# A change to a kernel

A Trainium2 kernel in raw Bass. Each change is traced through the code before it is run; then its result is given, and at the end why.

## The inputs

The reference program's inputs, by name, type and shape:

~~~text
x: float32 [8, 256, 1024]
itok_B_0_2: int32 [8]
itok_B_0_23: int32 [8]
L0_cond_W: float32 [1024, 1024]
L0_cond_lora_A: float32 [5, 1024, 32]
L0_cond_lora_B_w: float32 [1024, 32]
L1_cond_W: float32 [1024, 1024]
L1_cond_b: float32 [1024]
L1_cond_lora_As: float32 [32, 1024, 16]
L1_cond_lora_Bs: float32 [32, 16, 1024]
~~~

## The kernel

This version passes the check below. Parts that the changes do not touch are left out, as marked.

~~~python
from contextlib import ExitStack
import concourse.bass as bass
from concourse import mybir
ACT = mybir.ActivationFunctionType
ALU = mybir.AluOpType
F32 = mybir.dt.float32
F32R = mybir.dt.float32r
T = 512
NK = 8
NO = 8
R = 32
NB = 6
NRAW = 3
LOAD_RATE = 245.0
WARM = 9
S0, S1 = 16.0 / 32.0, 32.0 / 16.0
PASSES = ((0, 0), (0, 1), (1, 0))
ORDER = (("A11", "B11"), ("A12", "B21"), ("S1", "T1"), ("S4", "B22"), ("S2", "T2"), ("S3", "T3"), ("A22", "T4"))
class Token:
    def __init__(self):
        self.sem = self.value = self.end = None
        self.due = 1e9
        self.made = False
class Job:
    def __init__(self, lane, waits, emit, token, took):
        self.lane, self.waits, self.emit, self.token, self.took = lane, waits, emit, token, took
        self.due = 1e9
        self.kb = 0
class Plan:
    def __init__(self):
        self.jobs = []
    def put(self, lane, waits, emit, token, took):
        for t in waits:
            assert t.made
        token.made = True
        self.jobs.append(Job(lane, list(waits), emit, token, took))
    def rehearse(self, first_matmul):
        now = first_matmul
# ... lines 39 to 51 left out
        order = {n: [] for n in lanes}
        waiting = {n: list(j) for n, j in lanes.items()}
        def ready(job):
            if any(t.end is None for t in job.waits):
                return None
            return max([0.0] + [t.end for t in job.waits])
        while at_pe < len(tensor) or any(waiting.values()):
            best = None
            for n in waiting:
                found = [(max(free[n], r), j.due, i, j) for i, j in enumerate(waiting[n]) for r in [ready(j)] if r is not None]
                if found:
                    soonest = min(f[0] for f in found)
# ... lines 64 to 84 left out
        return order, tensor
def wait_all(eng, waits, done):
    for t in waits:
        if done.get(t.sem, 0) < t.value:
            done[t.sem] = t.value
            eng.wait_ge(t.sem, t.value)
def bass_blocks(nc, x, labels, w0, a0, b0, w1, bias, a1, b1, out):
    ctx = ExitStack()
    with ctx:
        def sb(name, shape, dt, where=None):
            return (where or ctx).enter_context(nc.sbuf_tensor(name, shape, dt))
        def sem(name):
            return ctx.enter_context(nc.semaphore(name))
        wb = {n: sb("w_" + n, [128, 4, 512], F32) for n in ("A11", "A12", "A21", "B11", "B12", "B21", "B22")}
        bstk_home = ExitStack()
        wb["A22"] = sb("w_A22", [128, 4, 512], F32, bstk_home)
        bstk_home.close()
        bstk = [sb(f"bstk{n}", [128, 1024], F32R) for n in range(2)]
        mb = {n: sb("m_" + n, [128, 4, 512], F32) for n in ("11", "12", "21", "22")}
        small = ExitStack()
        a1s = [sb(f"a1{j}", [128, NK, 128], F32R, small) for j in "hl"]
        a1raw = sb("a1raw", [128, 8, NK, 16], F32, small)
        b0s = sb("b0s", [128, NK, 4, R], F32R, small)
        ct = [sb(f"ct{j}", [128, 512], F32R, small) for j in "hl"]
        b0raw = sb("b0raw", [128, NK, R], F32, small)
        small.close()
        keep = {n: sb("keep_" + n, [128, 4, 512], F32) for n in ("w", "s1", "s5")}
        ar = [[sb(f"ar{h}{j}", [128, 4, 4, 128], F32R) for j in "hl"] for h in range(2)]
        br = [sb(f"br{j}", [128, NB, 512], F32R) for j in "hl"]
        side = [sb(f"side{j}", [128, 2, 512], F32R) for j in "hl"]
        astk = sb("astk", [128, 2, NK, 128], F32R)
        ctile = sb("ctile", [128, NK, 128], F32)
        fsrc = sb("fsrc", [128, 128], F32R)
        fstk = sb("fstk", [128, 2, 128], F32R)
        dstk = sb("dstk", [128, 1024], F32R)
        temps = ExitStack()
        dtmp = [sb(f"dtmp{n}", [R, 512], F32, temps) for n in range(3)]
        temps.close()
        pstk = [[sb(f"pstk{n}{l}", [128, T], F32R) for l in range(2)] for n in range(2)]
        raw = [sb(f"raw{n}", [128, 512], F32) for n in range(NRAW)]
        ones = sb("ones", [128, 128], F32)
        eye = sb("eye", [128, 128], F32)
        eye_r = sb("eye_r", [128, 128], F32R)
        bias_t = sb("bias_t", [128, NO], F32)
        label_t = sb("label_t", [1, 16], mybir.dt.int32)
        ps = [ctx.enter_context(nc.psum_tensor(f"ps{i}", [128, 512], F32)) for i in range(8)]
        s_pe, s_act, s_dve, s_pool = sem("s_pe"), sem("s_act"), sem("s_dve"), sem("s_pool")
        s_tile = {(n, k): sem(f"s_{n}{k}") for n in wb for k in range(4)}
        s_keep = {(n, k): sem(f"s_{n}{k}") for n in keep for k in range(4)}
        s_raw = [sem(f"s_raw{n}") for n in range(NRAW)]
        s_a1, s_b0, s_lab, s_bias = sem("s_a1"), sem("s_b0"), sem("s_lab"), sem("s_bias")
        counts, tokens, label = {}, {}, {}
        plan = Plan()
        def tk(*name):
            return tokens.setdefault(name, Token())
        def alias(name, other):
            tokens[name] = tk(*other)
        def act(waits, emit, token, took):
            plan.put("act", waits, emit, token, took)
        def dve(waits, emit, token, took):
            plan.put("dve", waits, emit, token, took)
        def pool(waits, emit, token, took):
            plan.put("pool", waits, emit, token, took)
        def transfer(waits, pairs, s, token, kb, numbers=(), top=0, count=1):
            def emit(eng):
                for i in numbers:
                    if i not in label:
                        label[i] = eng.value_load(label_t[:, i:i + 1], min_val=0, max_val=top)
                for dst, src in pairs():
                    eng.dma_start(dst, src).then_inc(s, 16)
            plan.put("sp", list(waits) + ([tk("labels")] if numbers else []), emit, token, 0.45 * count)
            plan.jobs[-1].kb = kb
            counts[s] = counts.get(s, 0) + 16 * count
            token.sem, token.value = s, counts[s]
        bank_free = {}
        def pe(out_ap, lhs, rhs, start, waits=(), name=None):
            n = 1
            for s in rhs.shape[1:]:
                n *= s
            plan.put("pe", waits, (out_ap, lhs, rhs, start), tk(*name) if name else Token(), max(n / 2400 + 0.0133, 0.107))
            plan.jobs[-1].named = bool(name)
        def take(bank):
            return bank_free.pop(bank, [])
        tk("warm").made, tk("warm").end = True, 4.0
        dve([], lambda e: e.memset(fstk[:, :, :].bitcast(F32), 0.0), tk("fzero"), 0.3)
        dve([], lambda e: e.memset(ones[:, :], 1.0), tk("ones"), 0.2)
        pool([tk("ones")], lambda e: e.affine_select(
            eye[:, :], ones[:, :], [[-1, 128]], ALU.is_equal, 0.0, base=0, channel_multiplier=1), tk("eye"), 0.4)
        act([tk("eye")], lambda e: e.activation(eye_r[:, :], eye[:, :], ACT.Copy), tk("eye_r"), 0.3)
        dve([], lambda e: e.memset(astk[:, :, :, 64:128].bitcast(F32), 0.0), tk("zero"), 0.9)
        transfer([], lambda: [(label_t[:, :], labels)], s_lab, tk("labels"), 1)
        plan.jobs[-1].due = 3.0
        transfer([], lambda: [(bias_t[:, :], bias)], s_bias, tk("bias"), 4)
        where = {}
        def split(waits, spare, src, hi, lo, h, l, wide=1, scale=1.0):
            act(waits + spare, lambda e: e.activation(hi, src, ACT.Copy, scale=scale), h, 0.2 + 0.43 * wide)
            dve([h], lambda e: e.tensor_tensor(lo, src, hi.bitcast(F32), ALU.subtract), l, 0.15 + 0.54 * wide)
        def same(name, ks):
            for k in ks[1:]:
                alias(name + (k,), name + (ks[0],))
            return tk(*name, ks[0])
        def split_a(n, ks):
            stage, name = n // 7, ORDER[n % 7][0]
            part = slice(ks[0], ks[-1] + 1)
            src = where[stage, name][:, part, :].rearrange("p k (o c) -> p o k c", o=4)
            spare = [] if n < 2 else [tk("ct", 0, 0)] if n == 2 else [tk("P", n - 2, 3)]
            hi, lo = (ar[n % 2][j][:, :, part, :] for j in range(2))
            split([tk("f", stage, name, k) for k in ks], spare, src, hi, lo, same(("A", 0, n), ks), same(("A", 1, n), ks), len(ks))
        def slot(n, k):
            return (4 * n + k) % NB
        def split_b(n, ks):
            stage, name = n // 7, ORDER[n % 7][1]
            src = where[stage, name][:, ks[0]:ks[-1] + 1, :]
            used = [4 * n + k - NB for k in ks]
            spare = [tk("Bk", m // 4, m % 4) for m in used if m >= 0]
            hi, lo = (br[j][:, slot(n, ks[0]):slot(n, ks[-1]) + 1, :] for j in range(2))
            split([tk("f", stage, name, k) for k in ks], spare, src, hi, lo, same(("B", 0, n), ks), same(("B", 1, n), ks), len(ks))
        def b_tile(n, k, j):
            return br[j][:, slot(n, k), :]
        PAIRS = ((0, 1), (2, 3))
        def split_operands(n, groups=PAIRS):
            for ks in groups:
                split_b(n, ks)
                split_a(n, ks)
        def combine(stage, name, one, other, op, place, spare, groups=PAIRS):
            where[stage, name] = place
            for ks in groups:
                part = slice(ks[0], ks[-1] + 1)
                ins = [where[stage, b][:, part, :] for b in (one, other)]
                dve([tk("f", stage, b, k) for b in (one, other) for k in ks] + [t for k in ks for t in spare(k)],
                    lambda e, part=part, ins=ins: e.tensor_tensor(place[:, part, :], ins[0], ins[1], op),
                    same(("f", stage, name), ks), 0.15 + 0.54 * len(ks))
        def side_tiles(stage, name, ks, spare):
            src = where[stage, name][:, ks[0]:ks[-1] + 1, :]
            hi, lo = (side[j][:, :, :] for j in range(2))
            split([tk("f", stage, name, k) for k in ks], spare, src, hi, lo, same(("side", 0, stage), ks), same(("side", 1, stage), ks), len(ks))
        def xbank(stage, i):
            return 4 * (stage % 2) + i
        def ybank(stage, i):
            return 4 - 4 * (stage % 2) + i
        def bank_of(n, i):
            stage, p = n // 7, n % 7
            if p in (0, 4, 5, 6):
                return xbank(stage, i)
            turn = (0, 1, 0, 1) if stage == 0 else (1, 3, 1, 3) if p == 2 else (0, 1, 3, 0)
            return ybank(stage, turn[i])
        def step(n, i, k, end=None):
            p, bank = n % 7, bank_of(n, i)
            for a, b in PASSES:
                begins = k == 0 and (a, b) == (0, 0)
                waits = [tk("A", a, n, k), tk("B", b, n, k)]
                if begins:
                    waits = (take(bank) if p < 4 else [tk("kept", n - 4 if p == 4 else n - 1, i)]) + waits
                last_one = (a, b) == (1, 0)
                name = end if last_one and end else ("Bk", n, k) if last_one and i == 3 and n else None
                pe(ps[bank][:, :], ar[n % 2][a][:, i, k, :], b_tile(n, k, b), begins and p < 4, waits, name)
        def tile(n, i, keep_it=False):
            for k in range(4):
                step(n, i, k, ("P", n, i) if k == 3 else None)
            if i == 3:
                alias(("Bk", n, 3), ("P", n, 3))
            if keep_it:
                kept(n, i, tk("P", n, i))
        def store(stage, block, i, c, a, done, cols):
            transfer([done], lambda: [(out[2 * (stage - 1) + c, 4 * a + i][:, cols], keep[block][:, i, cols])], s_keep[block, i],
                     tk("stored", stage, block, i, c, a), 256)
        def kept(n, i, done, half=None):
            stage, p, bank = n // 7, n % 7, bank_of(n, i)
            cols = slice(0, 512) if half is None else slice(256 * half, 256 * half + 256)
            z = ps[bank][:, cols]
            token = tk("kept", n, i) if half is None else tk("kept", n, i, half)
            s1, s5, w = (where[b, stage][:, i, cols] for b in ("s1", "s5", "w"))
            def add(waits, dst, other, a):
                if stage == 0:
                    dve(waits, lambda e: e.tensor_tensor(dst, z, other, ALU.add), token, 0.72)
                else:
                    dve(waits + [tk("bias")], lambda e: e.scalar_tensor_tensor(
                        out=dst, in0=z, scalar=bias_t[:, 4 * a + i:4 * a + i + 1], in1=other, op0=ALU.add, op1=ALU.add), token, 0.76)
            def matrix(name):
                for s in (1, 2):
                    tokens["f", s, name, i] = token
            if p == 0:
                spare = {0: [], 1: [tk("tr", 1)], 2: [tk("stored", 1, "s1", i, 0, 1)] if stage == 2 else []}[stage]
                act([done] + spare, lambda e: e.activation(s1, z, ACT.Copy), token, 0.65)
            elif p == 1:
                add([done, tk("kept", n - 1, i)], s1, s1, 0)
                bank_free[bank] = [token]
                if stage == 0:
                    matrix("A11")
                else:
                    store(stage, "s1", i, 0, 0, token, cols)
            elif p == 2:
                spare = {0: [], 1: [tk("tr", 1)], 2: [tk("stored", 1, "s5", i, 1, 1)] if stage == 2 else []}[stage]
                act([done] + spare, lambda e: e.activation(s5, z, ACT.Copy), token, 0.65)
                bank_free[bank] = [token]
            elif p == 3:
                used = [tk("B", 1, n - 1, i), tk("f", stage, "T2", i)]
                dve([done, tk("kept", n - 1, i)] + used, lambda e: e.tensor_tensor(w, z, s5, ALU.add), token, 0.72)
                bank_free[bank] = [token]
            elif p == 4:
                add([done, tk("kept", n - 1, i)], w, w, 0)
                if stage == 0:
                    matrix("A21")
                else:
                    store(stage, "w", i, 1, 0, token, cols)
            elif p == 5:
                add([done] + ([tk("s5b", stage, i)] if stage else [tk("kept", n - 2, i)]), s5, s5, 1)
                if stage == 0:
                    matrix("A22")
                else:
                    store(stage, "s5", i, 1, 1, token, cols)
            else:
                if stage == 0:
                    act([done], lambda e: e.activation(mb["21"][:, i, :], z, ACT.Copy), token, 0.65)
                    matrix("A12")
                else:
                    act([done, tk("bias"), tk("stored", stage, "s1", i, 0, 0)], lambda e: e.activation(
                        s1, z, ACT.Identity, bias=bias_t[:, 4 + i:5 + i]), token, 0.7)
                    store(stage, "s1", i, 0, 1, token, cols)
                bank_free[bank] = [token]
# ... lines 305 to 309 left out
        def sum_s1(stage):
            place = where[stage, "A21"]
            combine(stage, "S1", "A21", "A22", ALU.add, place, lambda k: [])
        def sum_s2_s4(stage):
            if stage == 0:
                old2, old4 = (lambda k: [tk("A", 1, 0, k)]), (lambda k: [tk("A", 1, 1, k)])
            else:
                old2 = lambda k: [tk("A", 1, 4, k), tk("f", 0, "S3", k), tk("f", 0, "S4", k)]
                old4 = lambda k: [tk("A", 1, 3, k)]
            combine(stage, "S2", "S1", "A11", ALU.subtract, wb["A11"], old2)
            combine(stage, "S4", "A12", "S2", ALU.subtract, wb["A12"], old4)
        def sum_s3(stage):
            old = (lambda k: [tk("A", 1, 2, k), tk("f", 0, "S2", k)]) if stage == 0 else (lambda k: [tk("A", 1, 5, k)])
            combine(stage, "S3", "A22", "S2", ALU.subtract, wb["A21"], old)
        def sum_t1(stage, groups=PAIRS):
            old = {0: lambda k: [], 1: lambda k: [tk("tr", 1)], 2: lambda k: [tk("stored", 1, "w", k, 1, 0)]}[stage]
            combine(stage, "T1", "B12", "B11", ALU.subtract, where["w", stage], old, groups)
        def sum_t2(stage):
            old = (lambda k: [tk("side", 1, stage, k)]) if stage else (lambda k: [])
            combine(stage, "T2", "B22", "T1", ALU.subtract, where[stage, "B12"], old)
        def sum_t3(stage):
            combine(stage, "T3", "T2", "B11", ALU.subtract, where[stage, "B11"], lambda k: [tk("B", 1, 7 * stage, k)])
        def sum_t4(stage):
            combine(stage, "T4", "B21", "T2", ALU.subtract, where[stage, "B21"], lambda k: [tk("B", 1, 7 * stage + 1, k)])
        def load_w(name, k):
            a, b = int(name[1]) - 1, int(name[2]) - 1
            src = w0[4 * b + k, a] if name[0] == "A" else w1[4 * a + k, b]
            where[0, name] = wb[name]
            diag = name in ("A11", "A22", "B11", "B22")
            loaded = tk("loaded", name, k) if diag else tk("f", 0, name, k)
            transfer([], lambda: [(wb[name][:, k, :], src)], s_tile[name, k], loaded, 256)
            if diag:
                block = wb[name][:, k, 128 * k:128 * k + 128]
                dve([loaded, tk("eye")], lambda e: e.tensor_tensor(block, block, eye[:, :], ALU.add), tk("f", 0, name, k), 0.3)
# ... lines 344 to 356 left out
        def a1_part(h):
            return [a1s[j][:, 4 * h:4 * h + 4, :].rearrange("p k (s r) -> p s k r", s=8) for j in range(2)]
# ... lines 359 to 370 left out
        def down(bank, n, h, start, end, more=()):
            for k in range(4):
                for j in range(2):
                    first = k == 0 and j == 0
                    name = end if (k, j) == (3, 1) else ("Bk", n, k) if n == 0 and j == 1 else None
                    pe(ps[bank][:, :], b0s[:, 4 * h + k, :, :].rearrange("p q r -> p (q r)"), b_tile(n, k, j), first and start,
                       (take(bank) if first and start else list(more) if first else []) + [tk("b0l"), tk("B", j, n, k)], name)
        def across(bank, h, moving, marks, start, ks, end):
            rows = 4 * (h > 0)
            for k in ks:
                for a, b in PASSES:
                    first = k == 0 and (a, b) == (0, 0)
                    pe(ps[bank][:, :], a1s[a][:, rows + k, :], moving(k, b), first and start,
                       (take(bank) if first and start else []) + [tk("a1", a, h)] + marks(k, b),
                       end if k == ks[-1] and (a, b) == (1, 0) else None)
        def left_ring(n):
            return (lambda k, j: ar[n % 2][j][:, :, k, :]), (lambda k, j: [tk("A", j, n, k)])
        def rows_sum(bank, done, cols, dst, name, spare):
            act([done] + spare, lambda e: e.activation(dtmp[0][:, cols], ps[bank][R:2 * R, cols], ACT.Copy), tk("t", *name), 0.6)
            dve([tk("t", *name)], lambda e: e.tensor_tensor(dst, ps[bank][0:R, cols], dtmp[0][:, cols], ALU.add), tk("sum", *name), 0.7)
        def four_rows(src, dst, ready, name):
            for q in (0, 1, 3):
                act([ready], lambda e, q=q: e.activation(dst[q * R:(q + 1) * R, :], src, ACT.Copy, scale=S0), tk("four", q, *name), 0.65)
            dve([tk("four", 0, *name)], lambda e: e.scalar_tensor_tensor(
                out=dst[2 * R:3 * R, :], in0=src, scalar=S0, in1=dst[0:R, :].bitcast(F32), op0=ALU.mult, op1=ALU.subtract), tk("four", 2, *name), 0.7)
        def four_done(*name):
            return [tk("four", q, *name) for q in range(4)]
        def ct_split(bank, done, half):
            spare = [tk("tr", 0)] if half else []
            act([done] + spare, lambda e: e.activation(ct[0][:, :], ps[bank][:, :], ACT.Copy), tk("ct_h", half), 0.65)
            dve([tk("ct_h", half)], lambda e: e.tensor_tensor(ct[1][:, :], ps[bank][:, :], ct[0][:, :].bitcast(F32), ALU.subtract), tk("ct_l", half), 0.72)
            bank_free[bank] = [tk("ct_l", half)]
        def ct_turn(bank, half):
            for i in range(4):
                for j in range(2):
                    pe(ps[bank][:, 128 * i:128 * i + 128], ct[j][:, 128 * i:128 * i + 128], eye_r[:, :], j == 0,
                       (take(bank) if i == 0 and j == 0 else []) + [tk("ct_h", half), tk("ct_l", half), tk("eye_r")],
                       ("tr", half) if (i, j) == (3, 1) else None)
            act([tk("tr", half)], lambda e: e.activation(
                ctile[:, 4 * half:4 * half + 4, :], ps[bank][:, :].rearrange("p (k r) -> p k r", k=4), ACT.Copy), tk("ctile", half), 0.65)
            bank_free[bank] = [tk("ctile", half)]
        Y = [ybank(0, i) for i in range(4)]
# ... lines 413 to 429 left out
        bank_free[Y[1]] = [tk("sum", "f")]
# ... lines 431 to 438 left out
        bank_free[Y[3]] = [tk("sum", "d", 0)]
# ... lines 440 to 455 left out
        def side_across(ks):
            across(Y[3], 2, lambda k, j: side[j][:, k % 2, :], lambda k, j: [tk("side", j, 0, k)], False, ks, ("sx", ks[-1]))
# ... lines 458 to 468 left out
        bank_free[Y[2]] = [tk("sum", "d2")]
        dve([tk("sum", "d2")], lambda e: e.tensor_tensor(dtmp[2][:, :], dtmp[2][:, :], dtmp[1][:, :], ALU.add), tk("sum", "d", 1), 0.7)
        four_rows(dtmp[2][:, :], dstk[:, 512:1024], tk("sum", "d", 1), ("d", 1))
        tile(3, 2, True)
        ct_turn(Y[3], 1)
# ... lines 474 to 478 left out
        def load_x(stage, name):
            old = took_by[name]
            place = where[stage - 1, old]
            where[stage, name] = place
            home = [h for h in wb if wb[h] is place][0]
            b, c = int(name[1]) - 1, int(name[2]) - 1
            n = 7 * (stage - 1)
            for k in range(4):
                spare = {"B12": [tk("B", 1, n + 4, k), tk("f", stage - 1, "T3", k), tk("f", stage - 1, "T4", k)],
                         "B22": [tk("B", 1, n + 3, k), tk("f", stage - 1, "T2", k)],
                         "B11": [tk("B", 1, n + 5, k)], "B21": [tk("B", 1, n + 6, k)]}[old]
                transfer(spare, lambda k=k: [(place[:, k, :], x[2 * (stage - 1) + c, 4 * b + k])], s_tile[home, k],
                         tk("f", stage, name, k), 256)
        n_raw = [0]
        raw_free = [[]] * NRAW
        def load_raw(parts, count, name, numbers, top):
            s = n_raw[0] % NRAW
            n_raw[0] += 1
            transfer(raw_free[s], lambda: parts(raw[s]), s_raw[s], tk("raw", *name), 256, numbers, top, count)
            return s
        def load_a0(c):
            def parts(s):
                view = s[:, :].rearrange("p (b f) -> p b f", b=2)
                return [(view[:, b], a0[bass.ds(label[2 * c + b], 1)].rearrange("s p f -> (s p) f")) for b in range(2)]
            s = load_raw(parts, 2, ("a0", c), (2 * c, 2 * c + 1), 4)
            src = raw[s][:, :].rearrange("p (m r) -> p m r", r=R)
            view = astk[:, :, :, :].rearrange("p b k f -> p (b k) f")
            spare = [tk("zero")] + ([tk("la", c - 1)] if c else [])
            split([tk("raw", "a0", c)], spare, src, view[:, :, 0:R], view[:, :, R:2 * R], tk("ah", c), tk("al", c))
            raw_free[s] = [tk("al", c)]
            for b in range(2):
                src = ctile[:, :, 16 * (2 * c + b):16 * (2 * c + b) + 16]
                hi, lo = (astk[:, b, :, 64 + R * j + 16 * b:80 + R * j + 16 * b] for j in range(2))
                split([tk("ctile", 0), tk("ctile", 1)], spare, src, hi, lo, tk("ach", c, b), tk("ac", c, b), 0.25)
            spare = [tk("lf", c - 1)] if c else [tk("warm")]
            for b in range(2):
                src = fsrc[:, 16 * (2 * c + b):16 * (2 * c + b) + 16]
                dst = fstk[:, b, 64 + 16 * b:80 + 16 * b]
                pool(four_done("f") + spare, lambda e, dst=dst, src=src: e.tensor_copy(dst, src), tk("fc", c, b), 0.3)
        def load_b1(c):
            for h in range(2):
                def parts(s, h=h):
                    found = []
                    for b in range(2):
                        src = b1[bass.ds(label[8 + 2 * c + b], 1), h].rearrange("s r f -> (s r) f")
                        found += [(s[q * R + b * 16:q * R + b * 16 + 16, :], src) for q in range(4)]
                    return found
                s = load_raw(parts, 8, ("b1", c, h), (8 + 2 * c, 9 + 2 * c), 31)
                if c < 2:
                    spare = [t for k in range(4) for t in (tk("A", 1, 6, k), tk("f", 0, "S3", k), tk("f", 0, "S1", k), tk("side", 1, 0, k))]
                else:
                    spare = [tk("z", 1, "21" if c == 2 else "22", 3)]
                hi = bstk[c % 2][:, 512 * h:512 * (h + 1)]
                lo = bstk[c % 2][2 * R:3 * R, 512 * h:512 * (h + 1)]
                act([tk("raw", "b1", c, h)] + spare, lambda e, hi=hi, s=s: e.activation(hi, raw[s][:, :], ACT.Copy, scale=S1), tk("bh", c, h), 0.65)
                dve([tk("bh", c, h)], lambda e, lo=lo, s=s: e.scalar_tensor_tensor(
                    out=lo, in0=raw[s][2 * R:3 * R, :], scalar=S1, in1=lo.bitcast(F32), op0=ALU.mult, op1=ALU.subtract), tk("bl", c, h), 0.7)
                raw_free[s] = [tk("bl", c, h)]
        def low_a(c, bank, ks, moving, marks):
            for k in ks:
                for j in range(2):
                    for b in range(2):
                        first, end = (k, j, b) == (0, 0, 0), (k, j, b) == (NK - 1, 1, 1)
                        cols = slice(256 * b, 256 * b + 256)
                        ready = [tk(m, c) for m in ("ah", "al")] + [tk(m, c, s) for m in ("ach", "ac") for s in range(2)]
                        pe(ps[bank][:, cols], astk[:, b, k, :], moving(k, j)[:, cols], first,
                           (take(bank) + ready if first else []) + marks(k, j),
                           ("la", c) if end else ("lk", c, k) if (j, b) == (1, 1) else None)
        def low_rows(c, l, done, bank):
            dst, q = pstk[c % 2][l], 2 * l
            spare = [tk("z", 1, "21" if c == 2 else "22", 3)] if c >= 2 else four_done("d", 1) + [tk("sum", "d", 1)]
            g = [ps[bank][(q + n) * R:(q + n + 1) * R, :] for n in range(2)]
            act([done] + spare, lambda e: e.activation(dst[0:R, :], g[0], ACT.Copy), tk("p", 0, l, c), 0.6)
            act([done] + spare, lambda e: e.activation(dst[2 * R:3 * R, :], g[0], ACT.Copy), tk("p", 2, l, c), 0.6)
            dve([done] + spare, lambda e: e.tensor_copy(dst[3 * R:4 * R, :], g[1]), tk("p", 3, l, c), 0.6)
            dve([tk("p", 0, l, c), tk("p", 2, l, c)], lambda e: e.tensor_tensor(
                dst[R:2 * R, :], g[0], dst[0:R, :].bitcast(F32), ALU.subtract), tk("p", 1, l, c), 0.7)
        def rows_done(l, c):
            return [tk("p", q, l, c) for q in range(4)]
        def low_f(c, bank):
            for b in range(2):
                cols = slice(256 * b, 256 * b + 256)
                pe(ps[bank][:, cols], fstk[:, b, :], pstk[c % 2][0][:, cols], False,
                   [tk("fc", c, 0), tk("fc", c, 1)] + rows_done(0, c), ("lf", c) if b == 1 else None)
            low_rows(c, 1, tk("lf", c), bank)
            bank_free[bank] = rows_done(1, c)
        def low_b(stage, c, a, i, bank, start, name):
            o, chunk = 4 * a + i, 2 * (stage - 1) + c
            pe(ps[bank][:, :], dstk[:, 128 * o:128 * (o + 1)], pstk[c][0][:, :], start,
               (take(bank) if start else []) + four_done("d", a) + rows_done(0, chunk))
            pe(ps[bank][:, :], bstk[c][:, 128 * o:128 * (o + 1)], pstk[c][1][:, :], False,
               rows_done(1, chunk) + [tk("bh", chunk, a), tk("bl", chunk, a)], name)
        def x_ring(n, base):
            return (lambda k, j: b_tile(n, k - base, j)), (lambda k, j: [tk("B", j, n, k - base)])
        def x_side(stage):
            return (lambda k, j: side[j][:, k % 2, :]), (lambda k, j: [tk("side", j, stage, k)])
        def run_stage(stage):
            n, last = 7 * stage, stage == 2
            c0, c1 = 2 * (stage - 1), 2 * (stage - 1) + 1
            y = [ybank(stage, i) for i in range(4)]
            side_free = [tk("sx", 3)] if stage == 1 else [tk("lk", c0 - 1, 2), tk("lk", c0 - 1, 3)]
            side_tiles(stage, "B12", (0, 1), side_free)
            for i in range(3):
                tile(n, i, True)
            low_a(c0, y[2], range(4), *x_ring(n, 0))
            tile(n, 3, True)
            split_operands(n + 1)
            low_a(c0, y[2], range(4, 8), *x_ring(n + 1, 4))
            low_rows(c0, 0, tk("la", c0), y[2])
            tile(n + 1, 0)
            if stage == 1:
                sum_s2_s4(1)
            tile(n + 1, 1)
            low_f(c0, y[2])
            load_a0(c1)
            tile(n + 1, 2)
            for i in range(4):
                if i == 3:
                    tile(n + 1, 3)
                low_b(stage, 0, 0, i, bank_of(n + 1, i), False, ("z", stage, "11", i))
                kept(n + 1, i, tk("z", stage, "11", i))
            split_operands(n + 2)
            tile(n + 2, 0, True)
            low_a(c1, y[2], (0, 1), *x_side(stage))
            side_tiles(stage, "B12", (2, 3), [tk("lk", c1, 1)])
            sum_t2(stage)
            tile(n + 2, 1, True)
            tile(n + 2, 2, True)
            low_a(c1, y[2], (2, 3), *x_side(stage))
            tile(n + 2, 3, True)
            split_operands(n + 3)
            low_a(c1, y[2], range(4, 8), *x_ring(n + 3, 4))
            low_rows(c1, 0, tk("la", c1), y[2])
            tile(n + 3, 0)
            tile(n + 3, 1)
            low_f(c1, y[2])
            sum_t3(stage)
            if stage == 1:
                sum_s3(1)
                load_a0(c1 + 1)
            sum_t4(stage)
            tile(n + 3, 2)
            for i in range(4):
                if i == 3:
                    tile(n + 3, 3)
                low_b(stage, 1, 0, i, bank_of(n + 3, i), False, ("z", stage, "12", i))
                kept(n + 3, i, tk("z", stage, "12", i))
            split_operands(n + 4)
            tile(n + 4, 0, True)
            for i, bank in enumerate((y[1], y[3], y[2], y[0])):
                low_b(stage, 1, 1, i, bank, True, ("z", stage, "22", i))
                s5 = keep["s5"][:, i, :]
                dve([tk("z", stage, "22", i), tk("kept", n + 3, i)], lambda e, s5=s5, bank=bank: e.tensor_tensor(
                    s5, ps[bank][:, :], s5, ALU.add), tk("s5b", stage, i), 0.72)
                bank_free[bank] = [tk("s5b", stage, i)]
            if stage == 1:
                load_b1(3)
            for i in range(1, 4):
                tile(n + 4, i, True)
            split_operands(n + 5)
            if not last:
                load_x(stage + 1, "B21")
                load_x(stage + 1, "B11")
            for i in range(4):
                tile(n + 5, i, True)
            split_operands(n + 6)
            if not last:
                load_x(stage + 1, "B12")
                load_x(stage + 1, "B22")
                sum_t1(stage + 1)
            for i in range(4):
                tile(n + 6, i)
                low_b(stage, 0, 1, i, xbank(stage, i), False, ("z", stage, "21", i))
                for half in ((0, 1) if last and i == 3 else (None,)):
                    kept(n + 6, i, tk("z", stage, "21", i), half)
            if not last:
                load_b1(2)
                split_operands(n + 7)
        split_operands(4)
        for i in range(4):
            tile(4, i, True)
        split_operands(5)
        load_x(1, "B21")
        load_x(1, "B11")
        for i in range(4):
            tile(5, i, True)
        split_operands(6)
# ... lines 666 to 674 left out
        split_operands(7)
        for name in ("S1", "S2", "S3", "S4"):
            where[2, name] = {"S1": mb["12"], "S2": wb["A11"], "S3": wb["A21"], "S4": wb["A12"]}[name]
        run_stage(1)
        for name in ("S1", "S2", "S3", "S4"):
            for k in range(4):
                tokens["f", 2, name, k] = tk("f", 1, name, k)
        run_stage(2)
        order, tensor = plan.rehearse(5.0)
        for name, s in (("act", s_act), ("dve", s_dve), ("pool", s_pool)):
            for count, job in enumerate(order[name]):
                job.token.sem, job.token.value = s, count + 1
        count = 1
# ... lines 688 to 692 left out
        def run(eng, name, s):
            done = {}
            for job in order[name]:
                wait_all(eng, job.waits, done)
                job.emit(eng).then_inc(s, 1)
        with nc.Block() as block:
            @block.sync
            def _(eng):
                done = {}
                for job in order["sp"]:
                    wait_all(eng, job.waits, done)
                    job.emit(eng)
                for s in s_keep.values():
                    eng.wait_ge(s, counts[s])
            @block.scalar
            def _(eng):
                run(eng, "act", s_act)
            @block.vector
            def _(eng):
                run(eng, "dve", s_dve)
            @block.gpsimd
            def _(eng):
                run(eng, "pool", s_pool)
            @block.tensor
            def _(eng):
                done = {}
                wait_all(eng, [tk("fzero")], done)
                zeros = fstk[:, 0, :]
                for i in range(WARM):
                    ins = eng.matmul(ps[7][:, :], zeros, zeros.unsqueeze(1).to_broadcast([128, 4, 128]), start=True, stop=True)
                ins.then_inc(s_pe, 1)
                for job in tensor:
                    wait_all(eng, job.waits, done)
                    out_ap, lhs, rhs, first = job.emit
                    ins = eng.matmul(out_ap, lhs, rhs, start=first, stop=False, skip_group_check=True)
                    if job.named:
                        ins.then_inc(s_pe, 1)
def kernel(x, itok_B_0_2, itok_B_0_23, L0_cond_W, L0_cond_lora_A, L0_cond_lora_B_w,
# ... lines 731 to 734 left out
    def down(a, r):
        a = np.asarray(a)
        n = a.shape[0]
        return np.ascontiguousarray(a.reshape(n, NK, 128, r).transpose(0, 2, 1, 3)).reshape(n, 128, NK * r)
# ... lines 739 to 752 left out
    args = {n: nc.dram_tensor(f"in_{n}", a.shape, mybir.dt.from_np(a.dtype), kind="ExternalInput").ap()
            for n, a in arrays.items()}
    out = nc.dram_tensor("out_z", (4, NO, 128, T), F32, kind="ExternalOutput").ap()
# ... lines 756 to 760 left out
~~~

## The check

Each version is built for the chip and then run in the instruction-level simulator with its race detector on. The run must end, and the outputs must be finite and agree with the reference within bounds. A version can fail by a data race, a semaphore race, a deadlock, NaN or inf, wrong values, a read of memory that it has not written, or a refusal by the build. The simulator fills memory that was never written with NaN and refuses most reads of bytes that still belong to an earlier tile. The race detector takes semaphore waits and drains, with what follows from them, as order. Queue order serves between TensorE's matmuls and transposes, except in the row-tile case below; on another engine it does not order a compute instruction's write after an earlier compute instruction's read, whatever the distance. It also counts as data races, when nothing orders them, two engines on one PSUM bank and 32-partition quadrant, reads included; two matmuls from different row tiles of one tiling mode into one bank and quadrant; and two Pool instructions in which different Q7 cores both read or both write the same 16 partitions, the cores being counted from each operand's start partition. A wait on an engine's compute instruction covers its earlier compute instructions. Most reads of SBUF or PSUM bytes last written under another tensor's name are refused, padding included.

## Change 1, to the kernel above

~~~diff
--- before.py
+++ after.py
@@ -120,7 +120,9 @@
         temps = ExitStack()
         dtmp = [sb(f"dtmp{n}", [R, 512], F32, temps) for n in range(3)]
         temps.close()
-        pstk = [[sb(f"pstk{n}{l}", [128, T], F32R) for l in range(2)] for n in range(2)]
+        pstk = [[sb(f"pstk{n}{l}", [128, T // (l + 1)], F32R) for l in range(2)] for n in range(2)]
+        tail_rows = sb("tail_rows", [128, 1], F32)
+        less_tail = sb("less_tail", [128, 1], F32)
         raw = [sb(f"raw{n}", [128, 512], F32) for n in range(NRAW)]
         ones = sb("ones", [128, 128], F32)
         eye = sb("eye", [128, 128], F32)
@@ -171,7 +173,9 @@
         pool([tk("ones")], lambda e: e.affine_select(
             eye[:, :], ones[:, :], [[-1, 128]], ALU.is_equal, 0.0, base=0, channel_multiplier=1), tk("eye"), 0.4)
         act([tk("eye")], lambda e: e.activation(eye_r[:, :], eye[:, :], ACT.Copy), tk("eye_r"), 0.3)
-        dve([], lambda e: e.memset(astk[:, :, :, 64:128].bitcast(F32), 0.0), tk("zero"), 0.9)
+        dve([tk("eye")], lambda e: e.tensor_reduce(tail_rows[:, :], eye[:, :].rearrange("p (q h r) -> p h q r", q=4, h=2)[:, 1],
+                                                   mybir.AxisListType.XY, ALU.add), tk("tail_rows"), 0.2)
+        act([tk("tail_rows")], lambda e: e.activation(less_tail[:, :], tail_rows[:, :], ACT.Copy, scale=-1.0), tk("less_tail"), 0.3)
         transfer([], lambda: [(label_t[:, :], labels)], s_lab, tk("labels"), 1)
         plan.jobs[-1].due = 3.0
         transfer([], lambda: [(bias_t[:, :], bias)], s_bias, tk("bias"), 4)
@@ -238,8 +242,8 @@
                 last_one = (a, b) == (1, 0)
                 name = end if last_one and end else ("Bk", n, k) if last_one and i == 3 and n else None
                 pe(ps[bank][:, :], ar[n % 2][a][:, i, k, :], b_tile(n, k, b), begins and p < 4, waits, name)
-        def tile(n, i, keep_it=False):
-            for k in range(4):
+        def tile(n, i, keep_it=False, since=0):
+            for k in range(since, 4):
                 step(n, i, k, ("P", n, i) if k == 3 else None)
             if i == 3:
                 alias(("Bk", n, 3), ("P", n, 3))
@@ -503,25 +507,30 @@
             s = load_raw(parts, 2, ("a0", c), (2 * c, 2 * c + 1), 4)
             src = raw[s][:, :].rearrange("p (m r) -> p m r", r=R)
             view = astk[:, :, :, :].rearrange("p b k f -> p (b k) f")
-            spare = [tk("zero")] + ([tk("la", c - 1)] if c else [])
+            spare = [tk("la", c - 1)] if c else []
             split([tk("raw", "a0", c)], spare, src, view[:, :, 0:R], view[:, :, R:2 * R], tk("ah", c), tk("al", c))
             raw_free[s] = [tk("al", c)]
             for b in range(2):
                 src = ctile[:, :, 16 * (2 * c + b):16 * (2 * c + b) + 16]
-                hi, lo = (astk[:, b, :, 64 + R * j + 16 * b:80 + R * j + 16 * b] for j in range(2))
-                split([tk("ctile", 0), tk("ctile", 1)], spare, src, hi, lo, tk("ach", c, b), tk("ac", c, b), 0.25)
+                hi = astk[:, b, :, 64:112].rearrange("p k (n r) -> p k n r", n=3)
+                lo = astk[:, b, :, 112:128]
+                act([tk("ctile", 0), tk("ctile", 1)] + spare, lambda e, hi=hi, src=src: e.activation(
+                    hi, src.unsqueeze(2).to_broadcast([128, NK, 3, 16]), ACT.Copy), tk("ach", c, b), 0.52)
+                dve([tk("ach", c, b)], lambda e, hi=hi, lo=lo, src=src: e.tensor_tensor(
+                    lo, src, hi[:, :, 0, :].bitcast(F32), ALU.subtract), tk("ac", c, b), 0.3)
             spare = [tk("lf", c - 1)] if c else [tk("warm")]
             for b in range(2):
                 src = fsrc[:, 16 * (2 * c + b):16 * (2 * c + b) + 16]
-                dst = fstk[:, b, 64 + 16 * b:80 + 16 * b]
-                pool(four_done("f") + spare, lambda e, dst=dst, src=src: e.tensor_copy(dst, src), tk("fc", c, b), 0.3)
+                dst = fstk[:, b, 64:112].rearrange("p (n r) -> p n r", n=3)
+                pool(four_done("f") + spare, lambda e, dst=dst, src=src: e.tensor_copy(
+                    dst, src.unsqueeze(1).to_broadcast([128, 3, 16])), tk("fc", c, b), 0.3)
         def load_b1(c):
             for h in range(2):
                 def parts(s, h=h):
                     found = []
                     for b in range(2):
                         src = b1[bass.ds(label[8 + 2 * c + b], 1), h].rearrange("s r f -> (s r) f")
-                        found += [(s[q * R + b * 16:q * R + b * 16 + 16, :], src) for q in range(4)]
+                        found += [(s[64 * b + 16 * q:64 * b + 16 * q + 16, :], src) for q in range(4)]
                     return found
                 s = load_raw(parts, 8, ("b1", c, h), (8 + 2 * c, 9 + 2 * c), 31)
                 if c < 2:
@@ -529,11 +538,13 @@
                 else:
                     spare = [tk("z", 1, "21" if c == 2 else "22", 3)]
                 hi = bstk[c % 2][:, 512 * h:512 * (h + 1)]
-                lo = bstk[c % 2][2 * R:3 * R, 512 * h:512 * (h + 1)]
                 act([tk("raw", "b1", c, h)] + spare, lambda e, hi=hi, s=s: e.activation(hi, raw[s][:, :], ACT.Copy, scale=S1), tk("bh", c, h), 0.65)
-                dve([tk("bh", c, h)], lambda e, lo=lo, s=s: e.scalar_tensor_tensor(
-                    out=lo, in0=raw[s][2 * R:3 * R, :], scalar=S1, in1=lo.bitcast(F32), op0=ALU.mult, op1=ALU.subtract), tk("bl", c, h), 0.7)
-                raw_free[s] = [tk("bl", c, h)]
+                for b in range(2):
+                    rows = slice(64 * b + 32, 64 * b + 48)
+                    lo = bstk[c % 2][rows, 512 * h:512 * (h + 1)]
+                    dve([tk("bh", c, h)], lambda e, lo=lo, s=s, rows=rows: e.scalar_tensor_tensor(
+                        out=lo, in0=raw[s][rows, :], scalar=S1, in1=lo.bitcast(F32), op0=ALU.mult, op1=ALU.subtract), tk("bl", c, h, b), 0.7)
+                raw_free[s] = [tk("bl", c, h, 0), tk("bl", c, h, 1)]
         def low_a(c, bank, ks, moving, marks):
             for k in ks:
                 for j in range(2):
@@ -544,30 +555,61 @@
                         pe(ps[bank][:, cols], astk[:, b, k, :], moving(k, j)[:, cols], first,
                            (take(bank) + ready if first else []) + marks(k, j),
                            ("la", c) if end else ("lk", c, k) if (j, b) == (1, 1) else None)
-        def low_rows(c, l, done, bank):
-            dst, q = pstk[c % 2][l], 2 * l
-            spare = [tk("z", 1, "21" if c == 2 else "22", 3)] if c >= 2 else four_done("d", 1) + [tk("sum", "d", 1)]
-            g = [ps[bank][(q + n) * R:(q + n + 1) * R, :] for n in range(2)]
-            act([done] + spare, lambda e: e.activation(dst[0:R, :], g[0], ACT.Copy), tk("p", 0, l, c), 0.6)
-            act([done] + spare, lambda e: e.activation(dst[2 * R:3 * R, :], g[0], ACT.Copy), tk("p", 2, l, c), 0.6)
-            dve([done] + spare, lambda e: e.tensor_copy(dst[3 * R:4 * R, :], g[1]), tk("p", 3, l, c), 0.6)
-            dve([tk("p", 0, l, c), tk("p", 2, l, c)], lambda e: e.tensor_tensor(
-                dst[R:2 * R, :], g[0], dst[0:R, :].bitcast(F32), ALU.subtract), tk("p", 1, l, c), 0.7)
-        def rows_done(l, c):
-            return [tk("p", q, l, c) for q in range(4)]
+        def pstk_spare(c):
+            return [tk("z", 1, "21" if c == 2 else "22", 3)] if c >= 2 else four_done("d", 1) + [tk("sum", "d", 1)]
+        def rows_u(c, done, bank):
+            dst = pstk[c % 2][0]
+            g = [ps[bank][n * R:(n + 1) * R, :] for n in range(2)]
+            act([done] + pstk_spare(c), lambda e: e.activation(dst[0:R, :], g[0], ACT.Copy), tk("u", 0, c), 0.6)
+            act([done] + pstk_spare(c), lambda e: e.activation(dst[2 * R:3 * R, :], g[0], ACT.Copy), tk("u", 2, c), 0.6)
+            dve([done] + pstk_spare(c), lambda e: e.tensor_copy(dst[3 * R:4 * R, :], g[1]), tk("u", 3, c), 0.6)
+            dve([tk("u", 0, c), tk("u", 2, c)], lambda e: e.tensor_tensor(
+                dst[R:2 * R, :], g[0], dst[0:R, :].bitcast(F32), ALU.subtract), tk("u", 1, c), 0.7)
+        def u_done(c):
+            return [tk("u", q, c) for q in range(4)]
+        def rows_p(c, done, bank):
+            for b in range(2):
+                cols = slice(256 * b, 256 * b + 256)
+                first, second = (pstk[c % 2][1][64 * b + 32 * n:64 * b + 32 * n + 32, :] for n in range(2))
+                twice, other = (ps[bank][64 + 32 * n:96 + 32 * n, cols] for n in range(2))
+                act([done] + pstk_spare(c), lambda e, first=first, twice=twice: e.activation(first, twice, ACT.Copy), tk("p", 0, b, c), 0.4)
+                act([done] + pstk_spare(c), lambda e, second=second, other=other: e.activation(second, other, ACT.Copy), tk("p", 2, b, c), 0.4)
+            for b in range(2):
+                first = pstk[c % 2][1][64 * b:64 * b + 32, :]
+                twice = ps[bank][64:96, 256 * b:256 * b + 256]
+                dve([tk("p", 0, 0, c), tk("p", 0, 1, c), tk("less_tail")], lambda e, first=first, twice=twice, b=b: e.scalar_tensor_tensor(
+                    out=first, in0=first.bitcast(F32), scalar=less_tail[64 * b:64 * b + 32, :], in1=twice, op0=ALU.mult, op1=ALU.add),
+                    tk("p", 1, b, c), 0.45)
+        def p_done(c):
+            return [tk("p", q, b, c) for q in range(3) for b in range(2)]
         def low_f(c, bank):
             for b in range(2):
                 cols = slice(256 * b, 256 * b + 256)
                 pe(ps[bank][:, cols], fstk[:, b, :], pstk[c % 2][0][:, cols], False,
-                   [tk("fc", c, 0), tk("fc", c, 1)] + rows_done(0, c), ("lf", c) if b == 1 else None)
-            low_rows(c, 1, tk("lf", c), bank)
-            bank_free[bank] = rows_done(1, c)
-        def low_b(stage, c, a, i, bank, start, name):
-            o, chunk = 4 * a + i, 2 * (stage - 1) + c
-            pe(ps[bank][:, :], dstk[:, 128 * o:128 * (o + 1)], pstk[c][0][:, :], start,
-               (take(bank) if start else []) + four_done("d", a) + rows_done(0, chunk))
-            pe(ps[bank][:, :], bstk[c][:, 128 * o:128 * (o + 1)], pstk[c][1][:, :], False,
-               rows_done(1, chunk) + [tk("bh", chunk, a), tk("bl", chunk, a)], name)
+                   [tk("fc", c, 0), tk("fc", c, 1)] + u_done(c), ("lf", c) if b == 1 else None)
+            rows_p(c, tk("lf", c), bank)
+            bank_free[bank] = p_done(c)
+        def low_b(stage, c, a, tiles, banks, start, name, after=()):
+            chunk = 2 * (stage - 1) + c
+            def whole():
+                for i, bank in zip(tiles, banks):
+                    o = 4 * a + i
+                    pe(ps[bank][:, :], dstk[:, 128 * o:128 * (o + 1)], pstk[c][0][:, :], start,
+                       (take(bank) if start else list(after)) + four_done("d", a) + u_done(chunk))
+            def halves(turn):
+                for n in range(2):
+                    b, o = (n + turn) % 2, 4 * a + tiles[n]
+                    rows, cols = slice(64 * b, 64 * b + 64), slice(256 * b, 256 * b + 256)
+                    pe(ps[banks[n]][:, cols], bstk[c][rows, 128 * o:128 * (o + 1)], pstk[c][1][rows, :], False,
+                       p_done(chunk) + [tk("bh", chunk, a), tk("bl", chunk, a, 0), tk("bl", chunk, a, 1)] + list(after),
+                       name + (tiles[n],) if turn else None)
+                    plan.jobs[-1].took = 0.065
+            return whole, halves
+        def low_b_between(stage, c, a, tiles, banks, name, after=()):
+            whole, halves = low_b(stage, c, a, tiles, banks, False, name, after)
+            halves(0)
+            whole()
+            halves(1)
         def x_ring(n, base):
             return (lambda k, j: b_tile(n, k - base, j)), (lambda k, j: [tk("B", j, n, k - base)])
         def x_side(stage):
@@ -584,7 +626,7 @@
             tile(n, 3, True)
             split_operands(n + 1)
             low_a(c0, y[2], range(4, 8), *x_ring(n + 1, 4))
-            low_rows(c0, 0, tk("la", c0), y[2])
+            rows_u(c0, tk("la", c0), y[2])
             tile(n + 1, 0)
             if stage == 1:
                 sum_s2_s4(1)
@@ -592,11 +634,12 @@
             low_f(c0, y[2])
             load_a0(c1)
             tile(n + 1, 2)
-            for i in range(4):
-                if i == 3:
+            for two in PAIRS:
+                if two == (2, 3):
                     tile(n + 1, 3)
-                low_b(stage, 0, 0, i, bank_of(n + 1, i), False, ("z", stage, "11", i))
-                kept(n + 1, i, tk("z", stage, "11", i))
+                low_b_between(stage, 0, 0, two, [bank_of(n + 1, i) for i in two], ("z", stage, "11"))
+                for i in two:
+                    kept(n + 1, i, tk("z", stage, "11", i))
             split_operands(n + 2)
             tile(n + 2, 0, True)
             low_a(c1, y[2], (0, 1), *x_side(stage))
@@ -608,7 +651,7 @@
             tile(n + 2, 3, True)
             split_operands(n + 3)
             low_a(c1, y[2], range(4, 8), *x_ring(n + 3, 4))
-            low_rows(c1, 0, tk("la", c1), y[2])
+            rows_u(c1, tk("la", c1), y[2])
             tile(n + 3, 0)
             tile(n + 3, 1)
             low_f(c1, y[2])
@@ -618,15 +661,24 @@
                 load_a0(c1 + 1)
             sum_t4(stage)
             tile(n + 3, 2)
-            for i in range(4):
-                if i == 3:
+            for two in PAIRS:
+                if two == (2, 3):
                     tile(n + 3, 3)
-                low_b(stage, 1, 0, i, bank_of(n + 3, i), False, ("z", stage, "12", i))
-                kept(n + 3, i, tk("z", stage, "12", i))
+                low_b_between(stage, 1, 0, two, [bank_of(n + 3, i) for i in two], ("z", stage, "12"))
+                for i in two:
+                    kept(n + 3, i, tk("z", stage, "12", i))
             split_operands(n + 4)
             tile(n + 4, 0, True)
-            for i, bank in enumerate((y[1], y[3], y[2], y[0])):
-                low_b(stage, 1, 1, i, bank, True, ("z", stage, "22", i))
+            turn = (y[1], y[3], y[2], y[0])
+            (whole0, halves0), (whole1, halves1) = (low_b(stage, 1, 1, two, [turn[i] for i in two], True, ("z", stage, "22")) for two in PAIRS)
+            whole0()
+            halves0(0)
+            whole1()
+            halves0(1)
+            halves1(0)
+            step(n + 4, 1, 0)
+            halves1(1)
+            for i, bank in enumerate(turn):
                 s5 = keep["s5"][:, i, :]
                 dve([tk("z", stage, "22", i), tk("kept", n + 3, i)], lambda e, s5=s5, bank=bank: e.tensor_tensor(
                     s5, ps[bank][:, :], s5, ALU.add), tk("s5b", stage, i), 0.72)
@@ -634,7 +686,7 @@
             if stage == 1:
                 load_b1(3)
             for i in range(1, 4):
-                tile(n + 4, i, True)
+                tile(n + 4, i, True, i == 1)
             split_operands(n + 5)
             if not last:
                 load_x(stage + 1, "B21")
@@ -646,11 +698,19 @@
                 load_x(stage + 1, "B12")
                 load_x(stage + 1, "B22")
                 sum_t1(stage + 1)
-            for i in range(4):
-                tile(n + 6, i)
-                low_b(stage, 0, 1, i, xbank(stage, i), False, ("z", stage, "21", i))
-                for half in ((0, 1) if last and i == 3 else (None,)):
-                    kept(n + 6, i, tk("z", stage, "21", i), half)
+            tile(n + 6, 0)
+            tile(n + 6, 1)
+            for two in PAIRS:
+                low_b_between(stage, 0, 1, two, [xbank(stage, i) for i in two], ("zb", stage, "21"),
+                              [tk("kept", n + 5, i) for i in two])
+            kept(n + 6, 0, tk("zb", stage, "21", 0))
+            kept(n + 6, 1, tk("zb", stage, "21", 1))
+            tile(n + 6, 2)
+            kept(n + 6, 2, tk("P", n + 6, 2))
+            tile(n + 6, 3)
+            for half in ((0, 1) if last else (None,)):
+                kept(n + 6, 3, tk("P", n + 6, 3), half)
+            alias(("z", stage, "21", 3), ("P", n + 6, 3))
             if not last:
                 load_b1(2)
                 split_operands(n + 7)
~~~

### Trace

1. Hunks in order.
- `pstk[n][1]` shrinks to [128, 256]; new `tail_rows`, `less_tail` [128, 1].
- The memset of `astk[..., 64:128]` and token `zero` go; a reduce of `eye` writes `tail_rows`, ACT negates it into `less_tail`.
- `tile` gains `since`.
- `load_a0`: `astk` columns 64:112 get three copies of hi, 112:128 lo; `fstk` 64:112 three copies.
- `load_b1`: raw partitions `64b+16q`; lo rows `64b+32..64b+48`; `bl` tokens per b.
- `low_rows` splits into `rows_u` and `rows_p`; `low_b` into `whole` (K=128) and `halves` (K=64, operands starting at partition 0 or 64).
- `run_stage`: paired calls, a new order in the "22" and "21" blocks, alias of `("z", stage, "21", 3)`.

2. First writes. `astk` 0:64 comes from `split`, 64:112 from ACT, 112:128 from DVE, for both b: all columns are written without the memset. `fstk` 112:128 stays zero from `fzero`. `pstk[c][1]`: `first` and `second` cover partitions 0-31, 32-63, 64-95, 96-127. The dropped `zero` wait guarded only the memset.

3. Aliasing of `temps`. Per partition, `dtmp` 0, 1, 2 span bytes 0-2048, 2048-4096, 4096-6144. The new layout from the same base: `pstk00` 0-2048, `pstk01` 2048-3072, `pstk10` 3072-5120, `pstk11` 5120-6144, exactly 6144. `tail_rows` starts at 6144, outside `dtmp`, so its early write meets no live `dtmp`, given the stack reuse that `close()` and the `pstk_spare` waits indicate. `pstk_spare` for c<2 waits on `four_done("d", 1)` and `("sum","d",1)`, the last readers of `dtmp[1]` and `dtmp[2]`. Total space shrinks by about 2 KiB.

4. Values. `tail_rows[p]` sums `eye` over columns 32q+16+r: 1 where p%32 ≥ 16. So `less_tail` is 0 or -1. PSUM rows 64:112 hold three copies of the hi-weight result P, rows 112:128 the lo-weight result. `first` = P_hi twice; the DVE op gives rows 0:16 = 0·first + P, rounded to P_hi, and rows 16:32 = P − P_hi. `second` = [P_hi, P from lo weights]. Per b, `bstk` rows are [hi, hi, lo, hi] (q=2 is rows 32:48). The products: P_hi·B_hi, P_lo·B_hi, P_hi·B_lo, P'·B_hi, the same four terms as before. `fstk` fills rows 64:112 to match. Columns: b takes `256b`. The arithmetic holds.

5. Start partitions. `scalar_tensor_tensor` in `rows_p`: `in0` and `less_tail` both start at 64b; `in1` is PSUM. The Trainium skill (VectorE: DVE Perf Modes) says the back end compares the SBUF inputs, pointer scalar included; they agree. In `load_b1` both inputs start at 32 or 96. Halves: lhsT and rhs both start at 64b, output at partition 0, a matching tile position.

6. Row tiles on TensorE. `halves(0)`: n=0, b=0, bank A, rows 0-63; n=1, b=1, bank B, rows 64-127. `halves(1)`: n=0, b=1, bank A, rows 64-127; n=1, b=0, bank B, rows 0-63. So bank A receives writes from both row tiles, on all four quadrants (M=128), and so does bank B. The waits of `halves(1)` are `p_done`, `bh`, `bl`, `after`: no TensorE token. Only full-array matmuls lie between: `whole()` in `low_b_between` (into A then B), `whole1()` between `halves0(0)` and `halves0(1)`, `step(n + 4, 1, 0)` between `halves1(0)` and `halves1(1)`. Does an interposed full-array matmul order them? The Trainium skill (TensorE: Matmul & The Clock Gate) states that matmuls start and end in program order and that overlap comes from differing row groups; a K=128 matmul occupies both row groups, so it separates the two on the array. The check's rule names different row tiles "of one tiling mode", and the mode changes at each interposed matmul. The rule as stated makes no explicit exception for this, so the place stays open as a risk; every such pair in the code has an interposed full matmul, including the one pulled forward by `since`.

7. ACT against DVE on one bank in `rows_p`. ACT order as planned: (0,0) reads partitions 64:96, (2,0) 96:128, (0,1) 64:96, (2,1) 96:128. DVE reads 64:96 after `("p",0,0)` and `("p",0,1)`, both ACT readers of quadrant 2. ACT's remaining reads are in quadrant 3, a different quadrant, which the Trainium skill (PSUM — Partial Sum Buffer) reports as clean. `rows_u` keeps the waits of `low_rows` with l=0. `bank_free` lists all six `p` tokens.

8. Write after read.
- `pstk[c][1]`, c=2 waits on `("z",1,"21",3)`, now `("P",13,3)`, issued after every `low_b_between` of stage 1. c=3 waits on `("z",1,"22",3)`, named in `halves1(1)` at n=1, tile 3, the last reader.
- `astk` hi waits on `("la", c-1)`. The earlier DVE read `("ac", c-1)` is in `ready` of `low_a`, so it precedes `la`.
- `fstk` waits on `lf` or `warm`; the Pool copies take the same partitions in and out.
- `raw_free` holds both `bl` tokens, each after `bh`.

9. Accumulation flags. "22": `whole0` starts y[1], y[3] with `take`, `whole1` starts y[2], y[0]; each bank is started before its halves. In "11", tiles 0 and 1 use turn[0], turn[1], tiles 2 and 3 use y[3], y[0]. `tile(n + 1, 2)` goes to y[3]; `tile(n + 1, 3)` takes y[0] after `kept(n+1, 0)` has set `bank_free`. With p=3 the same turn (0,1,3,0) applies.

10. "21" block. Tiles 2 and 3 get the low-rank terms before `tile(n + 6, i)`; p=6 never starts, so the sum order is free. `after` waits on `("kept", n+5, i)`, the DVE read of that bank, in both halves and whole. `kept(n+6, 0)` waits on `("zb",…,0)`; the next matmul, `halves(1)` n=1, writes bank 1 only, and the pair (2,3) writes other banks.

11. `step(n + 4, 1, 0)` waits on `("kept", n, 1)` and writes xbank 1, not a y bank; `tile(n + 4, 1, True, True)` runs `range(True, 4)`, k=1..3. For i=3 `since` is False, so `Bk` names remain. All waited tokens are made before use: `("s5b")` follows the "22" names, `less_tail` is made at the top. The numbering of TensorE tokens and part of `rehearse` are left out.

12. Weighing. No unwritten read, wrong value or cyclic wait follows from the printed lines. The riskiest new access is `halves(1)` writing a bank that the other row tile wrote in `halves(0)`; the lines that close it are `whole()`, `whole1()` and `step(n + 4, 1, 0)`. If the detector does not take those as order, a race is reported at the first `low_b_between`. The forecast is a pass, with that race as the main alternative.

Verdict before the run: it passes the check (chance of passing: 62 in 100).

### Result

The version failed with a data race.

~~~text
PsumBankConflict: PSUM bank conflict (core 0): PE WRITE(ps0) and the earlier PE WRITE(ps0) both use PSUM bank 0, partitions 0-31, and nothing orders them: the earlier instruction is PE instruction #576 and engine PE is only synchronized with PE instructions through #563. PSUM collision: two Tensor Engine matmuls from different row tiles (stationary operands at SBUF partitions 0 and 64, tiling mode 64x128) write the same PSUM bank quadrant (partitions 0-127 and 0-127) without ordering. The PE array runs different row tiles of one tiling mode concurrently; on trn2 this is NRT error 1004 (PSUM_COLLISION) at 4 or more fp32 columns per matmul and silently wrong sums at 1-2 columns.
Prior Instruction I-2257 :  PE Matmult wait:S[s_act]>=105 out=[dt.float32@ps0_set:[[512, 128], [1, 256]]] in=[dt.float32r@pstk01_set:[[256, 64], [1, 256]], dt.float32r@bstk0_set:[[1024, 64], [1, 128]]] start_tensor_calc=False stop_tensor_calc=False tile_size=(64, 128) tile_position=(0, 0) 
Current Instruction I-2261 :  PE Matmult out=[dt.float32@ps0_set+256:[[512, 128], [1, 256]]] in=[dt.float32r@pstk01_set+16384:[[256, 64], [1, 256]], dt.float32r@bstk0_set+65536:[[1024, 64], [1, 128]]] start_tensor_calc=False stop_tensor_calc=False tile_size=(64, 128) tile_position=(64, 0)  update:S[s_pe]++1
~~~

## Trying a fix

Step 6 is the place: I-2257 and I-2261 are tile 0's `halves(0)` and `halves(1)` into `ps0`, row tiles 0 and 64 of mode 64x128. The interposed `whole()` gives no order. Each second half must wait for its bank's first half, in all blocks.

~~~diff
--- before.py
+++ after.py
@@ -602,6 +602,7 @@
                     rows, cols = slice(64 * b, 64 * b + 64), slice(256 * b, 256 * b + 256)
                     pe(ps[banks[n]][:, cols], bstk[c][rows, 128 * o:128 * (o + 1)], pstk[c][1][rows, :], False,
-                       p_done(chunk) + [tk("bh", chunk, a), tk("bl", chunk, a, 0), tk("bl", chunk, a, 1)] + list(after),
-                       name + (tiles[n],) if turn else None)
+                       p_done(chunk) + [tk("bh", chunk, a), tk("bl", chunk, a, 0), tk("bl", chunk, a, 1)] + list(after)
+                       + ([tk("half", *name, tiles[n])] if turn else []),
+                       (() if turn else ("half",)) + name + (tiles[n],))
                     plan.jobs[-1].took = 0.065
             return whole, halves
~~~

Each first half now raises `s_pe` on completion, and the other row tile's matmul into that bank waits for it, in the "11", "12", "22" and "21" blocks. The awaited matmul is always earlier in the queue, so no cycle arises. The left-out numbering and `rehearse` likely treat any named TensorE token alike, even when TensorE itself waits on it; that and a hidden second fault are the risks. A pass is expected. Chance of passing: 82 in 100.

The patched version passed the check.

The run confirms that the waits on the `half` tokens satisfy the check in all four blocks together; no block was run alone, and the patched version was not run on a chip. The patch cures the fault with real completion order. It gives up any overlap of a bank's second half with its first, but keeps the split. The forecast's guess about the left-out numbering and `rehearse` did not stand in the way.

## Why change 1 failed

The deciding rule is the check's: queue order does not order matmuls across row tiles of one mode into one PSUM bank and quadrant. The message gives the reason: the PE array runs different row tiles of one tiling mode concurrently. The original `low_b` used full 128-row operands, where queue order sufficed.

Harm on a chip is unclear: overlap raises error 1004, but whether interposed full-array matmuls prevent it was not run.

The trace in hindsight. Step 6 found the pair and the missing TensorE wait, then weakened it: "a K=128 matmul occupies both row groups, so it separates the two on the array". Program order of starts and ends, on which it leaned, does not make the first matmul complete before the second starts. The step also treated "of one tiling mode" as possibly broken because "the mode changes at each interposed matmul". The rule compares the two matmuls, and both take 64 rows by `slice(64 * b, 64 * b + 64)`.

The check says queue order does not serve across row tiles of one mode into one bank and quadrant, and `if turn else None` leaves `halves(0)` with no increment to wait on. Step 6 admitted the rule had no explicit exception, yet step 12 listed `whole()`, `whole1()` and `step(n + 4, 1, 0)` as "the lines that close it". They contain no wait on the first half. The patched version supplies that wait.

"Only full-array matmuls lie between" holds for the two calls of `halves`, but not for the two matmuls of one pair: a 64-row half into the other bank lies between those too.

To carry over. When a change splits matmuls into different row tiles of one tiling mode that write one PSUM bank and quadrant, look for a semaphore increment on the first, or on a later matmul queued before the second, and a wait for it, direct or through another engine, before the second, or for an explicit drain of TensorE between the two. Full-array matmuls queued between them do not count as order for this check.
